# A change to a kernel

A Trainium2 kernel in raw Bass. Each change is traced through the code before it is run; then its result is given, and at the end why.

## The inputs

The reference program's inputs, by name, type and shape:

~~~text
x: float32 [16, 64, 512]
ctx_4096: float32 [16, 64, 512]
pos_BxS2: int32 [16, 64]
mask_BxSxS2_ik0: int32 [16, 64, 64]
mask_1x1xSxS2_ff0: float32 [1, 1, 64, 64]
g_xattn: float32 [2]
g_ffn: float32 [2]
L0_xattn_Wq: float32 [512, 4096]
L0_xattn_Wk: float32 [512, 1024]
L0_xattn_Wv: float32 [512, 1024]
L0_xattn_Wo: float32 [4096, 512]
L0_ffn_gate_w: float32 [16, 512]
L0_ffn_u: float32 [896, 512]
L0_ffn_g: float32 [896, 512]
L0_ffn_d: float32 [512, 896]
L1_xattn_Wq: float32 [4096, 512]
L1_xattn_Wk: float32 [1024, 512]
L1_xattn_Wv: float32 [1024, 512]
L1_xattn_Wo: float32 [512, 4096]
L1_xattn_q_norm_w: float32 [128]
L1_xattn_k_norm_w: float32 [128]
L1_ffn_A: float32 [4, 16, 512]
L1_ffn_B: float32 [4, 512, 16]
L1_ffn_Wr: float32 [4, 512]
~~~

## The kernel

This version passes the check below. Parts that the changes do not touch are left out, as marked.

~~~python
from contextlib import ExitStack
import concourse.bass as bass
import numpy as np
from concourse import mybir
P = 128
B, S, E = 16, 64, 512
T = B * S
NT = T // P
KC = E // P
H, G, D = 32, 8, 128
J = H // G
GB = 4
NB = G // GB
# ... lines 14 to 46 left out
def build(nc, x, ctx_in, pos, mask0, mask1, g_xattn, g_ffn, Wq0, Wk0, Wv0, Wo0, gate_w, up_w, glu_w, down_w,
# ... lines 48 to 60 left out
    with stack:
# ... lines 62 to 72 left out
        kT_dram = nc.dram_tensor("kT_spill", [2, G, P, T], F32, kind="Internal").ap()
        v_hi_dram = nc.dram_tensor("v_hi_spill", [2, G, P, T], F32, kind="Internal").ap()
        v_lo_dram = nc.dram_tensor("v_lo_spill", [2, G, P, T], F32, kind="Internal").ap()
# ... lines 76 to 87 left out
        with ExitStack() as here:
            (wq_raw, wq_hi, wq_lo, wo_raw, wo_hi, wo_lo, kT, v_hi, v_lo, qT, s_sb, p_sb, pT, p_hi, p_lo, o_hi, o_lo,
             mx_a, mx_b, mx_c, sm_a, sm_b, sm_c, p_rec) = alloc(
                here, ("wq_raw", [P, KC, 512], F32), ("wq_hi", [P, KC, J * D], FR), ("wq_lo", [P, KC, J * D], FR),
                ("wo_raw", [P, J, E], F32), ("wo_hi", [P, J, E], FR), ("wo_lo", [P, J, E], FR),
                ("kT", [P, 2, HALF], F32), ("v_hi", [P, NT, D], FR), ("v_lo", [P, NT, D], FR),
# ... lines 94 to 130 left out
        units = 2 * G
        att_signals = {"wq_in": 16 * G, "wo_in": 16 * G, "k_in0": 16 * G, "k_in1": 16 * G, "v_in": 32 * G, "mask_in": 16 * 4 * 2 * PAIRS,
                       "wq_hi": J * G, "wq_lo": J * G, "wo_hi": J * G, "wo_lo": J * G}
# ... lines 134 to 152 left out
        def three(dst, l_hi, l_lo, r_hi, r_lo, first, last):
            nc.tensor.matmul(dst, l_hi, r_hi, start=first, stop=False)
# ... lines 155 to 231 left out
            dve.wait_ge(c["pos_f"], 4)
            dve.wait_ge(c["lane_f"], PC)
            for k in range(PC):
                nc.vector.tensor_scalar(onehot[:, k, :], pos_f[:, :], lane_f[:, k:k + 1], None, ALU.is_equal).then_inc(c["onehot"], 1)
            for i in range(NT):
                dve.wait_ge(c["ctx_hi"], i + 1)
                nc.vector.tensor_tensor(cT_lo[:, :, i * P:(i + 1) * P], ps_h[i % 2].rearrange("p (k t) -> p k t", k=KC),
                                        cT_hi[:, :, i * P:(i + 1) * P].bitcast(F32), ALU.subtract).then_inc(c["ctx_lo"], 1)
        def prep_pe(pe):
            c = prep
            pe.wait_ge(c["ident"], 1)
            for i in range(NT):
                if i % (NT // 2) == 0:
                    pe.wait_ge(c[f"ctx{2 * i // NT}"], 16)
                if i >= 2:
                    pe.wait_ge(c["ctx_lo"], i - 1)
                for k in range(KC):
                    last = nc.tensor.transpose(ps_h[i % 2][:, k * P:(k + 1) * P], c_raw[:, i, k * P:(k + 1) * P], ident[:, :])
                last.then_inc(c["ctx_t"], 1)
            pe.wait_ge(c["onehot"], PC)
            pe.wait_ge(c["rope"], 16)
            for n in range(4):
                kind, h = divmod(n, 2)
                for k in range(PC):
                    last = nc.tensor.matmul(ps_b[n][:, :], rope_sb[:, k, kind * D:(kind + 1) * D],
                                            onehot[:, k, h * HALF:(h + 1) * HALF], start=k == 0, stop=k == PC - 1)
                last.then_inc(c["table_q"], 1)
            for i in range(NT):
                for k in range(PC):
                    last = nc.tensor.matmul(ps_q[i // 4][:, (i % 4) * D:(i % 4 + 1) * D], onehot[:, k, i * P:(i + 1) * P],
                                            rope_sb[:, k, 2 * D:3 * D], start=k == 0, stop=k == PC - 1)
                last.then_inc(c["table_k"], 1)
        def prep_act(act):
            c = prep
            for i in range(NT):
                act.wait_ge(c["ctx_t"], i + 1)
                nc.scalar.activation(cT_hi[:, :, i * P:(i + 1) * P], ps_h[i % 2].rearrange("p (k t) -> p k t", k=KC),
                                     ACT.Copy).then_inc(c["ctx_hi"], 1)
            for n in range(4):
                kind, h = divmod(n, 2)
                act.wait_ge(c["table_q"], n + 1)
                nc.scalar.activation((cos_q, sin_q)[kind][:, h * HALF:(h + 1) * HALF], ps_b[n][:, :], ACT.Copy).then_inc(c["tables"], 1)
            for b in range(2):
                act.wait_ge(c["table_k"], 4 * b + 4)
                nc.scalar.activation(cs_k[:, 4 * b:4 * b + 4, :], ps_q[b].rearrange("p (i d) -> p i d", d=D), ACT.Copy).then_inc(c["tables"], 1)
        def kv_sync_load(sp, cb, b):
            lay, w = divmod(b, 2)
            src = (WK, WV)[w][lay]
            if lay == 0:
                view = src[:, cb * BW:(cb + 1) * BW].rearrange("(k p) c -> p k c", p=P)
            else:
                view = src[cb * BW:(cb + 1) * BW, :].rearrange("(r p) e -> p r e", p=P)
            sp.dma_start(kw_raw[:, w, :, :], view).then_inc(kv[f"raw{w}"], 16)
        def kv_sync_spill(sp, cb, b):
            c = kv
            lay, w = divmod(b, 2)
            if w == 0:
                sp.wait_ge(c[f"k_staged{lay}"], NT * (cb + 1))
                sp.dma_start(kT_dram[lay, cb * GB:(cb + 1) * GB, :, :].rearrange("g p t -> p g t"), kT_st[:, :, :]).then_inc(c["k_spilled"], 16)
            else:
                sp.wait_ge(c["v_hi"], NT * (2 * cb + lay + 1))
                sp.wait_ge(c["v_lo"], NT * (2 * cb + lay + 1))
                for st, dr in ((vs_hi, v_hi_dram), (vs_lo, v_lo_dram)):
                    for g in range(GB):
                        sp.dma_start(dr[lay, cb * GB + g, :, :].rearrange("p (i d) -> p i d", d=D), st[:, :, g * D:(g + 1) * D].bitcast(F32)).then_inc(c["v_spilled"], 16)
        def kv_sync(sp):
            c = kv
            kv_sync_load(sp, 0, 0)
            kv_sync_load(sp, 0, 1)
            prep_sync_late(sp)
            for cb in range(NB):
                for w in range(2):
                    sp.wait_ge(c["w0_hi"], 8 * cb + 4 * w + 4)
                    sp.wait_ge(c["w0_lo"], 8 * cb + 4 * w + 4)
                    kv_sync_load(sp, cb, 2 + w)
                kv_sync_spill(sp, cb, 0)
                kv_sync_spill(sp, cb, 1)
                for w in range(2):
                    if cb + 1 < NB:
                        sp.wait_ge(c["w1_t"], 8 * cb + 4 * w + 4)
# ... lines 312 to 317 stand in the diff
                w = b % 2
# ... lines 319 to 345 stand in the diff
                        pe.wait_ge(c["w0_hi"], 8 * cb + 4 * w + 4)
                        pe.wait_ge(c["w0_lo"], 8 * cb + 4 * w + 4)
                    else:
                        pe.wait_ge(c["w1_hi"], 8 * cb + 4 * w + 4)
# ... lines 350 to 356 stand in the diff
                        else:
                            pe.wait_ge(c[("k_read0", "k_done1")[bb // 2]], NT * cb + ii + 1)
                        for k in range(KC):
                            last = three(ps_q[i % 2][:, :], cT_hi[:, k, i * P:(i + 1) * P], cT_lo[:, k, i * P:(i + 1) * P],
                                         kw_hi[:, w, k, :], kw_lo[:, w, k, :], k == 0, k == KC - 1)
                        last.then_inc(c["tile"], 1)
                        if w == 0 and i >= 1:
                            keys_t(cb, lay, i - 1)
                        if w == 1 and i == 0:
# ... lines 366 to 379 stand in the diff
                        else:
                            act.wait_ge(c["w1_t"], 8 * cb + 4 * w + k + 1)
                            src = ps_b[2 + k % 2][:, :]
# ... lines 383 to 395 stand in the diff
                weights_hi(1)
                for i in range(NT - 1):
                    stage_keys(0, i)
                for i in range(NT):
                    values_hi(0, i)
                    if i == 0:
                        stage_keys(0, NT - 1)
                    if i == 3:
# ... lines 404 to 412 stand in the diff
                    nc.scalar.activation(k_ss[:, 1, :], k_ss[:, 0, :], ACT.Sqrt, bias=eps_ln[:, 0:1], scale=1.0 / D).then_inc(c["k_rms"], 1)
                    if i >= 1:
                        stage_keys(1, i - 1)
                    if i == 3:
                        weights_hi(3)
                for i in range(NT):
# ... lines 419 to 427 stand in the diff
                                            ALU.subtract).then_inc(c["w0_lo"], 1)
                for k in range(KC):
                    weights_lo(0, k)
                for i in range(NT):
                    pool.wait_ge(c["k_read0"], NT * cb + i + 1)
# ... lines 433 to 443 stand in the diff
                        dve.wait_ge(c["w1_hi"], 8 * cb + 4 * w + k + 1)
                        nc.vector.tensor_tensor(kw_lo[:, w, k, :], ps_b[2 + k % 2][:, :], kw_hi[:, w, k, :].bitcast(F32),
                                                ALU.subtract).then_inc(c["w1_lo"], 1)
                def values_lo(lay, i):
                    dve.wait_ge(c["v_hi"], NT * (2 * cb + lay) + i + 1)
                    nc.vector.tensor_tensor(vs_lo[:, i, :], ps_q[i % 2][:, :], vs_hi[:, i, :].bitcast(F32),
# ... lines 450 to 459 stand in the diff
                    cos = cs_k[:, i, 0:h].unsqueeze(1).to_broadcast([P, GB, h])
                    sin = cs_k[:, i, h:D].unsqueeze(1).to_broadcast([P, GB, h])
                    for u in range(2):
                        nc.vector.tensor_tensor(t1[:, :, u, :], key[:, :, u, :], cos, ALU.mult).then_inc(c["k_cos"], 1)
                    nc.vector.scalar_tensor_tensor(t2[:, :, 0, :], key[:, :, 1, :], -1.0, sin, ALU.mult, ALU.mult).then_inc(c["k_cos"], 1)
                    nc.vector.tensor_tensor(t2[:, :, 1, :], key[:, :, 0, :], sin, ALU.mult).then_inc(c["k_read0"], 1)
                for i in range(NT):
                    values_lo(0, i)
                    if i == 3:
                        weights_lo(2)
                for i in range(NT):
                    dve.wait_ge(c["k_sq"], NT * cb + i + 1)
                    nc.vector.tensor_reduce(k_ss[:, 0, :], k_sq[:, 0, :].rearrange("p (g d) -> p g d", g=GB), AX, ALU.add).then_inc(c["k_ssq"], 1)
                    dve.wait_ge(c["k_rms"], NT * cb + i + 1)
                    nc.vector.reciprocal(k_ss[:, 2, :], k_ss[:, 1, :]).then_inc(c["k_rrms"], 1)
                    dve.wait_ge(c["k_rrms"], NT * cb + i + 1)
                    if i < 2:
                        dve.wait_ge(c["k_t"], NT * (2 * cb + 1))
                    else:
                        dve.wait_ge(c["k_t"], NT * (2 * cb + 1) + i - 1)
                    nc.vector.tensor_tensor(k_t1[:, i % 2, :].rearrange("p (g d) -> p g d", g=GB), ps_q[i % 2].rearrange("p (g d) -> p g d", g=GB),
                                            wide(k_ss[:, 2, :], D), ALU.mult).then_inc(c["k_done1"], 1)
                    if i == 3:
# ... lines 483 to 488 stand in the diff
                if lay == 0:
                    view = Wq0.rearrange("(k p) (g n) -> g p k n", p=P, g=G)[g]
                else:
                    view = Wq1.rearrange("(g j p) e -> g p j e", p=P, g=G)[g]
                sp.dma_start(wq_raw[:, :, :], view).then_inc(c["wq_in"], 16)
            def load_wo(g):
                if lay == 0:
                    view = Wo0.rearrange("(g j p) e -> g p j e", p=P, g=G)[g]
                else:
                    view = Wo1.rearrange("(k p) (g n) -> g p k n", p=P, g=G)[g]
                sp.dma_start(wo_raw[:, :, :], view).then_inc(c["wo_in"], 16)
            def load_k(g, h):
                sp.dma_start(kT[:, h, :], kT_dram[lay, g, :, h * HALF:(h + 1) * HALF]).then_inc(c[f"k_in{h}"], 16)
            def load_v(g):
                sp.dma_start(v_hi[:, :, :].bitcast(F32), v_hi_dram[lay, g].rearrange("p (i d) -> p i d", d=D)).then_inc(c["v_in"], 16)
                sp.dma_start(v_lo[:, :, :].bitcast(F32), v_lo_dram[lay, g].rearrange("p (i d) -> p i d", d=D)).then_inc(c["v_in"], 16)
            def wo_split(n):
                sp.wait_ge(*c("wo_hi", 4 * n))
                sp.wait_ge(*c("wo_lo", 4 * n))
            def wq_split(n):
                sp.wait_ge(*c("wq_hi", 4 * n))
                sp.wait_ge(*c("wq_lo", 4 * n))
            if lay == 0:
                sp.wait_ge(kv["k_spilled"], 16 * 2 * NB)
                sp.wait_ge(kv["v_spilled"], 16 * 2 * GB * 2 * NB)
            else:
                sp.wait_ge(moe["x_added"], NT)
            load_wq(0)
            if lay == 0:
                for h in range(2):
                    for par in range(2):
                        for kb in range(2):
                            q0 = par * S + kb * QB
                            for t in range(PAIRS):
                                sp.dma_start(mask_i[q0:q0 + QB, h, t, :, :],
                                             mask0[h * 2 * PAIRS + 2 * t + par, :, kb * QB:(kb + 1) * QB].rearrange("(a q) k -> q a k", q=QB)).then_inc(c["mask_in"], 16)
            else:
                for par in range(2):
                    for kb in range(2):
                        q0 = par * S + kb * QB
                        sp.dma_start(mask1_sb[q0:q0 + QB, :, :],
                                     mask1[0, 0, :, kb * QB:(kb + 1) * QB].rearrange("(a q) k -> q a k", q=QB)).then_inc(c["mask_in"], 16)
                sp.dma_start(qk_in[:, 0:1], q_norm.unsqueeze(1)).then_inc(c["qk_in"], 16)
                sp.dma_start(qk_in[:, 1:2], k_norm.unsqueeze(1)).then_inc(c["qk_in"], 16)
            load_k(0, 0)
            load_k(0, 1)
            load_wo(0)
            load_v(0)
            wq_split(1)
            load_wq(1)
            wq_split(2)
            load_wq(2)
            sp.wait_ge(*c("scored", 1))
            load_k(1, 0)
            def steady(g, wq, k):
                wo_split(g)
                load_wo(g)
                sp.wait_ge(*c("scored", 2 * g))
                load_k(g, 1)
                if wq:
                    wq_split(g + 2)
                    load_wq(g + 2)
                if k:
                    sp.wait_ge(*c("scored", 2 * g + 1))
                    load_k(g + 1, 0)
                sp.wait_ge(*c("o_done", 8 * g))
                load_v(g)
            for g in range(1, G - 2):
                steady(g, True, True)
            steady(G - 2, False, True)
            steady(G - 1, False, False)
# ... lines 560 to 566 stand in the diff
            step(G - 1, 1, True, True, True, False)
            step(G, 0, False, True, True, False)
            step(G, 1, False, False, True, False)
        def att_pe(pe, lay):
            c = att[lay]
            def project(g, h, j):
                n = 4 * (2 * g + h) + j
                if h == 0:
                    ready = 4 * g + (J if lay else j + 1)
                    pe.wait_ge(*c("wq_hi", ready))
                    pe.wait_ge(*c("wq_lo", ready))
                if not (isinstance(g, int) and n < 2):
                    pe.wait_ge(*c("q_rot" if lay else "q_read", n - 1))
                for k in range(KC):
                    last = three(ps_q[j % 2][:, :], wq_hi[:, k, j * D:(j + 1) * D], wq_lo[:, k, j * D:(j + 1) * D],
                                 hT_hi[:, k, h * HALF:(h + 1) * HALF], hT_lo[:, k, h * HALF:(h + 1) * HALF], k == 0, k == KC - 1)
                last.then_inc(c["q_done"], 1)
            def square_sums(u, h):
                pe.wait_ge(*c("q_sq", 4 * u + 4))
                if not (isinstance(u, int) and u == 0):
                    pe.wait_ge(*c("s_scaled", u))
                for t in range(PAIRS):
                    for par in range(2):
                        b = (2 * t + par) * S
                        last = nc.tensor.matmul(ps_s[par * S:(par + 1) * S, t * JS:(t + 1) * JS], ones[:, :], q_sq[:, :, b:b + S],
                                                start=True, stop=True)
                last.then_inc(c["ssq"], 1)
            def score(u, h, g):
                pe.wait_ge(*c("q_rot", 4 * u + 4))
                pe.wait_ge(*c(f"k_in{h}", 16 * (g + 1)))
                if lay:
                    pe.wait_ge(*c("r_ln", u + 1))
                elif not (isinstance(u, int) and u == 0):
                    pe.wait_ge(*c("s_turned", u))
                for t in range(PAIRS):
                    for par in range(2):
                        b = (2 * t + par) * S
                        last = nc.tensor.matmul(ps_s[par * S:(par + 1) * S, t * JS:(t + 1) * JS], kT[:, h, b:b + S], qT[:, h, :, b:b + S],
                                                start=True, stop=True)
                last.then_inc(c["scored"], 1)
            def values(u, h, g):
                pe.wait_ge(*c("p_hi", u + 1))
                pe.wait_ge(*c("p_lo", u + 1))
                pe.wait_ge(*c("v_in", 32 * (g + 1)))
                if not (isinstance(u, int) and u == 0):
                    pe.wait_ge(*c("y_added", 4 * u))
                if lay and h == 0:
                    pe.wait_ge(*c("wo_hi", 4 * g + 4))
                    pe.wait_ge(*c("wo_lo", 4 * g + 4))
                for n in range(4):
                    half, par = divmod(n, 2)
                    rows = slice(par * S, (par + 1) * S)
                    for tt in range(2):
                        t = 2 * half + tt
                        cols = slice(t * JS, (t + 1) * JS)
                        last = three(ps_b[n][:, tt * JS:(tt + 1) * JS], v_hi[rows, h * PAIRS + t, :], v_lo[rows, h * PAIRS + t, :],
                                     p_hi[rows, cols], p_lo[rows, cols], True, True)
                    last.then_inc(c["o_done"], 1)
            def project_out(u, h, g):
                for t in range(PAIRS):
                    if t % 2 == 0:
                        pe.wait_ge(*c("o_hi", 4 * u + t + 2))
                        pe.wait_ge(*c("o_lo", 4 * u + t + 2))
                    if t == 0 and h == 0:
                        pe.wait_ge(*c("wo_hi", 4 * g + 4))
                        pe.wait_ge(*c("wo_lo", 4 * g + 4))
                    for j in range(J):
                        last = three(ps_b[t][:, :], o_hi[:, t, j, :], o_lo[:, t, j, :], wo_hi[:, j, :], wo_lo[:, j, :], j == 0, j == J - 1)
                    last.then_inc(c["y_done"], 1)
            def wo_turn(g):
                pe.wait_ge(*c("wo_in", 16 * (g + 1)))
                if not (isinstance(g, int) and g == 0):
                    pe.wait_ge(*c("y_added", 8 * g))
                for j in range(J):
                    for k in range(KC):
                        last = nc.tensor.transpose(ps_b[j][:, k * P:(k + 1) * P], wo_raw[:, k, j * D:(j + 1) * D], ident[:, :])
                    last.then_inc(c["wo_t"], 1)
            def wq_turn(g, j):
                if j == 0:
                    pe.wait_ge(*c("wq_in", 16 * (g + 1)))
                    if not (isinstance(g, int) and g == 0):
# ... lines 648 to 653 left out
            def step(g, h, do_project, do_score, do_finish, next_wq):
                us, up = 2 * g + h - 1, 2 * g + h - 2
                if do_score and lay:
                    square_sums(us, 1 - h)
                for j in range(J):
                    if do_project:
                        project(g, h, j)
                    if lay and do_finish and h == 0 and j == 1:
                        wo_turn(g - 1)
                if do_score:
                    score(us, 1 - h, g if h else g - 1)
                if lay and next_wq:
                    wq_turn(g + 1, 0)
                    wq_turn(g + 1, 1)
                if do_finish:
                    values(up, h, g - 1)
                if lay and next_wq:
                    wq_turn(g + 1, 2)
                    wq_turn(g + 1, 3)
                if do_finish:
                    project_out(up, h, g - 1)
# ... lines 675 to 678 left out
            att_steps(pe, step)
        def att_act(act, lay):
            c = att[lay]
            def wq_high(g, j):
# ... lines 683 to 685 left out
                else:
                    act.wait_ge(*c("wq_in", 16 * (g + 1)))
                    if not (isinstance(g, int) and g == 0):
# ... lines 689 to 691 left out
            def wo_high(g, j):
# ... lines 693 to 695 left out
                else:
                    act.wait_ge(*c("wo_in", 16 * (g + 1)))
                    if not (isinstance(g, int) and g == 0):
# ... lines 699 to 701 left out
            def queries(u, h, j):
                act.wait_ge(*c("q_done", 4 * u + j + 1))
                if j == 0 and not (isinstance(u, int) and u == 0):
# ... lines 705 to 707 left out
            def norms(u):
# ... lines 709 to 711 left out
                if not (isinstance(u, int) and u == 0):
# ... lines 713 to 717 left out
            def probs_high(u):
                act.wait_ge(*c("p_turned", u + 1))
                if not (isinstance(u, int) and u == 0):
# ... lines 721 to 727 left out
            def step(g, h, do_project, do_score, do_finish, next_wq):
                uq, us, up = 2 * g + h, 2 * g + h - 1, 2 * g + h - 2
                if do_score and lay:
                    norms(us)
                for j in range(J):
                    if do_project and lay:
                        queries(uq, h, j)
                    if do_finish and h == 0 and j == 1:
                        for jj in range(J):
                            wo_high(g - 1, jj)
                if do_finish:
                    probs_high(up)
                if next_wq:
                    for j in range(J if lay == 0 else 2):
                        wq_high(g + 1, j)
                if do_finish:
                    for n in range(4):
                        out_high(up, n)
                if next_wq and lay:
                    for j in range(2, J):
                        wq_high(g + 1, j)
                if do_score:
                    exponentials(us)
# ... lines 751 to 754 left out
            att_steps(act, step)
        def att_pool(pool, lay):
# ... lines 757 to 790 left out
            def step(g, h, do_project, do_score, do_finish, next_wq):
                uq, us, up = 2 * g + h, 2 * g + h - 1, 2 * g + h - 2
                for j in range(J):
                    if do_project and lay == 0:
                        rotate(uq, h, j)
                    if do_finish and j == 1:
                        normalise(up)
                    if do_finish and lay == 0 and h == 0 and j >= 1:
                        for jj in ((0, 1), (2,), (3,))[j - 1]:
                            wo_low(g - 1, jj)
                    if do_finish and j == 2:
                        probs_low(up)
                if do_score:
                    mask(us, 1 - h)
                if next_wq and lay == 0:
                    wq_low(g + 1, 0)
                    wq_low(g + 1, 1)
                if do_score:
                    shift(us)
                if next_wq and lay == 0:
                    wq_low(g + 1, 2)
                    wq_low(g + 1, 3)
# ... lines 813 to 818 left out
            att_steps(pool, step)
        def att_dve(dve, lay):
# ... lines 821 to 828 left out
            def rotate(u, h, j):
                n = 4 * u + j
                dve.wait_ge(*c("q_done", n + 1))
                if not (isinstance(u, int) and n < 2):
# ... lines 833 to 881 left out
            def add_output(u, h, t):
                n = 4 * u + t
                dve.wait_ge(*c("y_done", n + 1))
                if not (isinstance(u, int) and u == 0):
# ... lines 886 to 889 left out
            def step(g, h, do_project, do_score, do_finish, next_wq):
                uq, us, up = 2 * g + h, 2 * g + h - 1, 2 * g + h - 2
                for j in range(J):
                    if do_project and lay == 0:
                        rotate(uq, h, j)
                    if do_finish and j == 0:
                        sums(up)
                    if do_finish and lay and h == 0 and j == 1:
                        for jj in range(J):
                            wo_low(g - 1, jj)
                    if do_finish and j == 2:
                        turn_probs(up)
                if do_score:
                    turn_scores(us, 1 - h)
                if next_wq and lay:
                    wq_low(g + 1, 0)
                    wq_low(g + 1, 1)
                if do_finish:
                    out_low(up, 0)
                    out_low(up, 1)
                if do_score:
                    maxima(us)
                if do_finish:
                    out_low(up, 2)
                    out_low(up, 3)
                if next_wq and lay:
                    wq_low(g + 1, 2)
                    wq_low(g + 1, 3)
                if do_finish:
                    for t in range(PAIRS):
                        add_output(up, h, t)
# ... lines 921 to 930 left out
            att_steps(dve, step)
        def moe_sync(sp):
            c = moe
            sp.wait_ge(*att[0]("y_added", 2 * G * PAIRS))
# ... lines 935 to 948 left out
        def moe_pe(pe):
            c = moe
            for m, (w, n) in enumerate(turns):
# ... lines 952 to 955 left out
                for k in range(KC):
                    if w == "r":
                        last = nc.tensor.transpose(ps_b[m % 2][:, k * P:k * P + NX], r_raw[:, k * P:(k + 1) * P], ident[0:NX, 0:NX])
                    elif w == "d":
# ... lines 960 to 977 left out
            def up(i, r, half):
# ... lines 979 to 981 left out
                if not (isinstance(i, int) and i == 0):
# ... lines 983 to 988 left out
            def hidden_t(i):
                pe.wait_ge(c["hid"], 2 * i + 2)
                if not (isinstance(i, int) and i == 0):
# ... lines 992 to 995 left out
            def down(i, r):
                pe.wait_ge(c["hdT_lo"], 2 * i + 2)
                if not (isinstance(i, int) and i < 2):
# ... lines 999 to 1013 left out
            with pe.Fori(1, NT // 2 - 1) as m:
# ... lines 1015 to 1019 left out
        def moe_act(act):
# ... lines 1021 to 1030 left out
            def silu(i, half):
                act.wait_ge(c["g_done"], 2 * i + half + 1)
                if not (isinstance(i, int) and i == 0):
                    act.wait_ge(c["gu"], 2 * i + half - 1)
                nc.scalar.activation(sg[:, half, :], ps_q[half][:, 0:FH], ACT.Silu, bias=zero_b[:, 0:1]).then_inc(c["silu"], 1)
            def tokens(i, r):
                if not (isinstance(i, int) and i < 2):
                    act.wait_ge(c["u_done"], 2 * i - 2)
                nc.scalar.activation(f_hi[:, r, :, :], hT_hi[:, :, bass.ts(i, P)].bitcast(F32), ACT.Copy).then_inc(c["f_hi"], 1)
            def hidden_hi(i):
                for b, (n0, n1) in enumerate(((0, 4), (4, FT))):
                    act.wait_ge(c["hid_t"], i + 1)
                    if not (isinstance(i, int) and i == 0):
# ... lines 1044 to 1057 left out
            with act.Fori(1, NT // 2 - 1) as m:
# ... lines 1059 to 1062 left out
        def moe_pool(pool):
            c = moe
            pool.wait_ge(*att[0]("y_added", 2 * G * PAIRS))
            nc.gpsimd.memset(x_top[:, :, :], -1.0).then_inc(c["top_clear"], 1)
            def tokens(i, r):
                if not (isinstance(i, int) and i < 2):
                    pool.wait_ge(c["u_done"], 2 * i - 2)
                nc.gpsimd.tensor_copy(f_lo[:, r, :, :], hT_lo[:, :, bass.ts(i, P)].bitcast(F32)).then_inc(c["f_lo"], 1)
            def weigh(i, half):
                pool.wait_ge(c["gu"], 2 * i + half + 1)
                if not (isinstance(i, int) and i == 0):
# ... lines 1074 to 1089 left out
            with pool.Fori(1, NT // 2 - 1) as m:
# ... lines 1091 to 1093 left out
        def moe_dve(dve):
            c = moe
            dve.wait_ge(*att[0]("y_added", 2 * G * PAIRS))
# ... lines 1097 to 1130 left out
            def gated(i, half):
                dve.wait_ge(c["silu"], 2 * i + half + 1)
                dve.wait_ge(c["u_done"], 2 * i + half + 1)
                if not (isinstance(i, int) and i == 0):
# ... lines 1135 to 1155 left out
            with dve.Fori(1, NT // 2 - 1) as m:
# ... lines 1157 to 1161 left out
        def lora_sync(sp):
            c = lora
            sp.wait_ge(*att[1]("y_added", 2 * G * PAIRS))
# ... lines 1165 to 1224 left out
        def lora_dve(dve):
# ... lines 1226 to 1228 left out
            dve.wait_ge(*att[1]("y_added", 2 * G * PAIRS))
# ... lines 1230 to 1324 left out
        def _(dve):
# ... lines 1326 to 1330 left out
            ln_stats_dve(dve, lns[1], lambda i: att[0]("y_added", 2 * (G - 1) * PAIRS + i + 1))
# ... lines 1332 to 1336 left out
            ln_stats_dve(dve, lns[3], lambda i: att[1]("y_added", 2 * (G - 1) * PAIRS + i + 1))
# ... lines 1338 to 1358 left out
~~~

## The check

Each version is built for the chip and then run in the instruction-level simulator with its race detector on. The run must end, and the outputs must be finite and agree with the reference within bounds. A version can fail by a data race, a semaphore race, a deadlock, NaN or inf, wrong values, a read of memory that it has not written, or a refusal by the build. The simulator fills memory that was never written with NaN and refuses most reads of bytes that still belong to an earlier tile.

## Change 1, to the kernel above

~~~diff
--- before.py
+++ after.py
@@ -312,6 +312,12 @@
                         kv_sync_load(sp, cb + 1, w)
                 kv_sync_spill(sp, cb, 2)
                 kv_sync_spill(sp, cb, 3)
+        def first(cb):
+            return isinstance(cb, int)
+        def column_blocks(eng, columns):
+            columns(0)
+            with eng.Fori(1, NB) as cb:
+                columns(cb)
         def kv_pe(pe):
             c = kv
             def weights_t(cb, b):
@@ -319,27 +325,25 @@
                 pe.wait_ge(c[f"raw{w}"], 16 * (2 * cb + 2))
                 for k in range(KC):
                     n = 8 * cb + 4 * w + k
-                    if b == 2 and k < 2:
-                        pe.wait_ge(c["w1_lo"], 8 * cb)
-                    else:
-                        pe.wait_ge(c["w1_lo"], n - 1)
+                    if not (first(cb) and n < 2):
+                        pe.wait_ge(c["w1_lo"], n - 1 if k >= 2 or b == 3 else 8 * cb)
                     for r in range(KC):
                         last = nc.tensor.transpose(ps_b[2 + k % 2][:, r * P:(r + 1) * P], kw_raw[:, w, r, k * P:(k + 1) * P], ident[:, :])
                     last.then_inc(c["w1_t"], 1)
             def keys_t(cb, lay, i):
                 pe.wait_ge(c[f"k_done{lay}"], NT * cb + i + 1)
-                if lay == 0 and i < 2:
+                if i >= 2:
+                    pe.wait_ge(c[f"k_staged{lay}"], NT * cb + i - 1)
+                elif lay:
+                    pe.wait_ge(c["k_staged0"], NT * (cb + 1))
+                elif not first(cb):
                     pe.wait_ge(c["k_staged1"], NT * cb)
-                elif i < 2:
-                    pe.wait_ge(c["k_staged0"], NT * (cb + 1))
-                else:
-                    pe.wait_ge(c[f"k_staged{lay}"], NT * cb + i - 1)
                 for g in range(GB):
                     last = nc.tensor.transpose(ps_b[i % 2][:, g * P:(g + 1) * P], k_t1[:, i % 2, g * D:(g + 1) * D], ident[:, :])
                 last.then_inc(c["k_t"], 1)
             pe.wait_ge(prep["ctx_lo"], NT)
             pe.wait_ge(prep["tables"], 6)
-            with pe.Fori(0, NB) as cb:
+            def columns(cb):
                 for b in range(4):
                     lay, w = divmod(b, 2)
                     if lay == 0:
@@ -350,7 +354,9 @@
                         pe.wait_ge(c["w1_lo"], 8 * cb + 4 * w + 4)
                     for i in range(NT):
                         bb, ii = (b, i - 2) if i >= 2 else (b - 1, NT - 2 + i)
-                        if bb < 0:
+                        if bb < 0 and first(cb):
+                            pass
+                        elif bb < 0:
                             pe.wait_ge(c["v_lo"], 2 * NT * cb)
                         elif bb % 2:
                             pe.wait_ge(c["v_lo"], NT * (2 * cb + bb // 2) + ii + 1)
@@ -366,14 +372,16 @@
                             keys_t(cb, lay, NT - 1)
                         if i == 3 and b in (1, 2):
                             weights_t(cb, b + 1)
+            column_blocks(pe, columns)
         def kv_act(act):
             c = kv
-            with act.Fori(0, NB) as cb:
+            def columns(cb):
                 def weights_hi(b):
                     lay, w = divmod(b, 2)
                     if lay == 0:
                         act.wait_ge(c[f"raw{w}"], 16 * (2 * cb + 1))
-                        act.wait_ge(c["tile"], 4 * NT * cb)
+                        if not first(cb):
+                            act.wait_ge(c["tile"], 4 * NT * cb)
                     for k in range(KC):
                         if lay == 0:
                             src = kw_raw[:, w, k, :]
@@ -383,13 +391,13 @@
                         nc.scalar.activation(kw_hi[:, w, k, :], src, ACT.Copy).then_inc(c[f"w{lay}_hi"], 1)
                 def stage_keys(lay, i):
                     act.wait_ge(c["k_t"], NT * (2 * cb + lay) + i + 1)
-                    if i == 0:
+                    if i == 0 and not (first(cb) and lay == 0):
                         act.wait_ge(c["k_spilled"], 16 * (2 * cb + lay))
                     nc.scalar.activation(kT_st[:, :, i * P:(i + 1) * P], ps_b[i % 2].rearrange("p (g t) -> p g t", g=GB),
                                          ACT.Copy).then_inc(c[f"k_staged{lay}"], 1)
                 def values_hi(lay, i):
                     act.wait_ge(c["tile"], NT * (4 * cb + 2 * lay + 1) + i + 1)
-                    if i == 0:
+                    if i == 0 and not (first(cb) and lay == 0):
                         act.wait_ge(c["v_spilled"], 16 * 2 * GB * (2 * cb + lay))
                     nc.scalar.activation(vs_hi[:, i, :], ps_q[i % 2][:, :], ACT.Copy).then_inc(c["v_hi"], 1)
                 weights_hi(0)
@@ -404,9 +412,7 @@
                         weights_hi(2)
                 for i in range(NT):
                     act.wait_ge(c["tile"], NT * (4 * cb + 2) + i + 1)
-                    if i == 0:
-                        act.wait_ge(c["k_ssq"], NT * cb)
-                    else:
+                    if not (first(cb) and i == 0):
                         act.wait_ge(c["k_ssq"], NT * cb + i)
                     nc.scalar.activation(k_sq[:, 0, :], ps_q[i % 2][:, :], ACT.Square).then_inc(c["k_sq"], 1)
                     act.wait_ge(c["k_ssq"], NT * cb + i + 1)
@@ -419,9 +425,10 @@
                     values_hi(1, i)
                     if i == 0:
                         stage_keys(1, NT - 1)
+            column_blocks(act, columns)
         def kv_pool(pool):
             c = kv
-            with pool.Fori(0, NB) as cb:
+            def columns(cb):
                 def weights_lo(w, k):
                     pool.wait_ge(c["w0_hi"], 8 * cb + 4 * w + k + 1)
                     nc.gpsimd.tensor_tensor(kw_lo[:, w, k, :], kw_raw[:, w, k, :], kw_hi[:, w, k, :].bitcast(F32),
@@ -433,11 +440,12 @@
                     nc.gpsimd.tensor_tensor(k_t1[:, i % 2, :], k_t1[:, i % 2, :], k_t2[:, i % 2, :], ALU.add).then_inc(c["k_done0"], 1)
                     if i < KC:
                         weights_lo(1, i)
+            column_blocks(pool, columns)
         def kv_dve(dve):
             c = kv
             h = D // 2
             dve.wait_ge(prep["tables"], 6)
-            with dve.Fori(0, NB) as cb:
+            def columns(cb):
                 def weights_lo(b):
                     w = b % 2
                     for k in range(KC):
@@ -450,10 +458,10 @@
                                             ALU.subtract).then_inc(c["v_lo"], 1)
                 for i in range(NT):
                     dve.wait_ge(c["tile"], NT * 4 * cb + i + 1)
-                    if i < 2:
+                    if i >= 2:
+                        dve.wait_ge(c["k_t"], NT * 2 * cb + i - 1)
+                    elif not first(cb):
                         dve.wait_ge(c["k_t"], NT * 2 * cb)
-                    else:
-                        dve.wait_ge(c["k_t"], NT * 2 * cb + i - 1)
                     key = ps_q[i % 2].rearrange("p (g u d) -> p g u d", g=GB, u=2)
                     t1 = k_t1[:, i % 2, :].rearrange("p (g u d) -> p g u d", g=GB, u=2)
                     t2 = k_t2[:, i % 2, :].rearrange("p (g u d) -> p g u d", g=GB, u=2)
@@ -483,6 +491,7 @@
                         weights_lo(3)
                 for i in range(NT):
                     values_lo(1, i)
+            column_blocks(dve, columns)
         def att_sync(sp, lay):
             c = att[lay]
             def load_wq(g):
@@ -560,7 +569,9 @@
         def att_steps(eng, step):
             step(0, 0, True, False, False, False)
             step(0, 1, True, True, False, True)
-            with eng.Fori(1, G - 1) as g:
+            step(1, 0, True, True, True, False)
+            step(1, 1, True, True, True, True)
+            with eng.Fori(2, G - 1) as g:
                 step(g, 0, True, True, True, False)
                 step(g, 1, True, True, True, True)
             step(G - 1, 0, True, True, True, False)
~~~

### Trace

1. The diff, hunk by hunk.
- Hunk 1 adds `first(cb)` (true for a Python int) and `column_blocks`, which emits `columns(0)` statically and then `Fori(1, NB)`. NB = 8 // 4 = 2, so the loop has one trip, cb = 1.
- Hunk 2 (`kv_pe`): rewrites the `w1_lo` wait in `weights_t` (banks `ps_b[2]`, `ps_b[3]`), the `k_staged` waits in `keys_t` (`ps_b[0]`, `ps_b[1]`), and turns the loop into `columns`.
- Hunk 3: drops the `v_lo` wait before `ps_q[i % 2]` for bb < 0, cb = 0.
- Hunk 4: calls `column_blocks(pe, ...)`; `kv_act` drops the `tile` wait in `weights_hi` for cb = 0.
- Hunk 5: drops the `k_spilled` and `v_spilled` waits for cb = 0, lay = 0 (`kT_st`, `vs_hi`).
- Hunk 6: merges the `k_ssq` waits before the write of `k_sq`.
- Hunks 7 and 8: peel ACT, POOL and DVE loops.
- Hunks 9 and 10: reorder the DVE `k_t` waits (`k_t1`, `k_t2`); call `column_blocks(dve, ...)`.
- Hunk 11: `att_steps` peels g = 1; the loop becomes `Fori(2, G - 1)`.

2. `weights_t`. Calls come from `weights_t(cb, b + 1)` with b in (1, 2), so the argument is 2 or 3 and w is 0 or 1; n = 8cb + 4w + k.
- cb = 0, b = 2: k = 0, 1 give n = 0, 1; old wait `w1_lo >= 0`, now skipped. k = 2, 3 give n - 1 = 1, 2 in both versions.
- cb = 0, b = 3: n = 4..7, no skip, waits 3, 4, 5, 6, as before.
- cb = 1 (loop variable): `first(cb)` is false, so `n < 2` is short-circuited and never evaluated on the loop variable. The conditional `k >= 2 or b == 3` uses Python ints only. b = 2: waits 8, 8, 9, 10. b = 3: n = 12..15, waits 11..14. These match the old values.
Does skipping expose `ps_b[2]`, `ps_b[3]` at their first use in this phase? Their earlier reader is the `cos_q`/`sin_q` copy in `prep_act`, which increments `tables`; `pe.wait_ge(prep["tables"], 6)` stays ahead of `columns(0)` and covers all six copies.

3. `keys_t`. Old: lay 0, i < 2 waits `k_staged1 >= NT*cb`; lay 1, i < 2 waits `k_staged0 >= NT*(cb+1)`; otherwise `k_staged{lay} >= NT*cb + i - 1`. New, with NT = 8:
- cb = 0, lay 0: i = 0, 1 no wait (old value 0); i = 2 waits 1; i = 7 waits 6.
- cb = 0, lay 1: i = 0, 1 wait `k_staged0 >= 8`; i = 2..7 wait `k_staged1` 1..6.
- cb = 1, lay 0: i = 0, 1 wait `k_staged1 >= 8`, the last reads of `ps_b[0]`, `ps_b[1]` by `stage_keys(1, 6)` and `stage_keys(1, 7)`; i = 7 waits `k_staged0 >= 14`.
- cb = 1, lay 1: i < 2 waits `k_staged0 >= 16`.
Only the zero threshold disappeared, and the first write to these banks again follows the `tables` wait.

4. The tile loop on PE. bb < 0 occurs only for b = 0, i = 0, 1. For cb = 0 the old wait was `v_lo >= 0`. For cb = 1 the wait remains `v_lo >= 16`, the count after both `values_lo` loops of cb = 0, which protects `ps_q[0]`, `ps_q[1]`. For cb = 0, the earlier readers of `ps_q` are the `cs_k` copies, the fifth and sixth increments of `tables`. The `elif bb % 2` and `else` branches are reached as before: the `pass` arm catches bb = -1 first, so `-1 % 2` is never taken.

5. ACT waits.
- `weights_hi`, lay 0: `tile >= 32*cb` was 0 for cb = 0; for cb = 1 it stays 32, after every matmul of cb = 0 has read `kw_hi`. The `raw{w} >= 16*(2cb+1)` wait remains: 16, then 48.
- `stage_keys`, i = 0: thresholds 16*(2cb + lay) are 0 (dropped), 16, 32, 48. The precedence `not (first(cb) and lay == 0)` keeps (0, 1). Each spill of `kT_st` increments 16, total 64 = `16 * 2 * NB` in `att_sync`, consistent.
- `values_hi`, i = 0: 128*(2cb + lay) gives 0 (dropped), 128, 256, 384. Each V spill issues 2 × 4 DMAs of 16 = 128; total 512 = `16 * 2 * GB * 2 * NB`.
- `k_ssq`: old i = 0 waits NT*cb, which equals NT*cb + 0. New: (0, 0) skipped; (0, 1) waits 1; (1, 0) waits 8; (1, 7) waits 15. The write of `k_sq[:, 0, :]` still follows the previous `tensor_reduce`.

6. DVE and POOL. DVE `k_t` waits: cb = 0, i < 2 skipped (old 0); i = 2 waits 1; cb = 1, i < 2 waits 16, i = 7 waits 22, protecting `k_t1` against the transposes. Does `k_t2` lose cover? Its reader is the POOL add, which increments `k_done0`, awaited by `keys_t` before `k_t` rises; that chain is unchanged. POOL loses no wait.

7. Can a removed zero wait have ordered anything? A wait for `>= 0` is met with no increment, so it ties to no producer. The Trainium skill, VectorE: DVE Perf Modes, lists the hang case of two SBUF inputs starting in different quadrants; the first DVE instructions after the removed wait read `key` from PSUM and `cos` from SBUF, one SBUF input, so that case does not arise. The transition from the static block into the loop keeps each engine's instruction sequence and every increment: `tile` reaches 64, `k_t` 32, `v_lo` 32 as before.

8. The `column_blocks` calls. Each sits after its `columns` definition at function level, once per engine: PE, ACT, POOL, DVE. Nested helpers close over the parameter `cb`. `kv_sync` already loops in Python and is untouched. No new buffer, operand or semaphore appears.

9. `att_steps`, g = 1 static. Sequence: (0,0), (0,1), (1,0), (1,1), loop g = 2..6, then g = 7 and 8: the same steps with the same flags. The risk is guards of the form `isinstance(...)`, now evaluated with ints.
- `project(1, 0, j)`: n = 8..11; `n < 2` false, waits 7..10 kept. h = 1: n = 12..15.
- `score`, `square_sums`: us = 1, 2; u != 0, waits kept.
- `values(up=0)` at step (1,0): skips the `y_added` wait, which for lay 0 is a zero wait. For lay 0, up = 1 waits 4.
- `wo_turn(0)`: skips its `y_added` wait.
- `wq_turn(2, ·)`, `wq_high(2, ·)`: g != 0, kept.
- DVE `rotate`: uq = 2, 3, n = 8..15, kept.
- `wo_high(0)`, `probs_high(0)`, `add_output(0)` and `norms`: guards for index 0 now fire where the index was formerly a loop expression. The waits under them are left out of the listing. The guards name index 0, the first use of that unit; in `values` the threshold there is 0 for lay 0.
- `out_high`, `normalise`, `sums`, `turn_probs` and others are left out.
Slices such as `h * PAIRS + t` depend on static h; g enters only wait values in the printed PE code.

10. Cross-phase cover for `values(0)`: `ps_b[n]` is first written there in the attention phase for lay 0. The old wait was zero-valued, so ordering against earlier users rested on `p_hi`, `p_lo` and `v_in`, all retained; `v_in` follows `k_spilled >= 64`, after the last `stage_keys` read.

11. Weighing. Every printed wait that vanished had threshold 0; every nonzero threshold is reproduced for cb = 0 and cb = 1, and the attention steps run in the same order. The riskiest new access is the static cb = 0 write of `ps_q` and `ps_b` with no `kv` wait, closed by `pe.wait_ge(prep["tables"], 6)`. Residual doubt lies in the unprinted guarded waits and the one-trip loop. The forecast is a pass.

Verdict before the run: it passes the check (chance of passing: 88 in 100).

### Result

The version failed with a data race.

~~~text
PsumBankConflict: PSUM bank conflict (core 0): PE WRITE(ps_q0) and the earlier DVE READ(ps_q0) both use PSUM bank 0, partitions 0-31, and nothing orders them: the earlier instruction is DVE instruction #115 and engine PE is only synchronized with DVE instructions through #114.
Prior Instruction I-7300 : DVE TensorTensor wait:S[kv_v_hi]>=15 out=[dt.float32r@vs_lo_set+3072:[[4096, 128], [1, 512]]] in=[dt.float32@ps_q0_set:[[512, 128], [1, 512]], dt.float32@vs_hi_set+3072:[[4096, 128], [1, 512]]] op=AluOpType.subtract  update:S[kv_v_lo]++1
Current Instruction I-2788 :  PE Matmult wait:S[kv_w0_lo]>=12 out=[dt.float32@ps_q0_set:[[512, 128], [1, 512]]] in=[dt.float32r@kw_hi_set:[[4096, 128], [1, 512]], dt.float32r@cT_hi_set:[[4096, 128], [1, 128]]] start_tensor_calc=True stop_tensor_calc=False tile_size=(128, 128) tile_position=(0, 0) 
~~~

## Trying a fix

The DVE read waits `v_hi >= 15` at offset 3072, so it is `values_lo(1, 6)` of cb = 0, instruction #115. The PE write waits `w0_lo >= 12`, so it is the first matmul of b = 0, i = 0, cb = 1. The code would put `v_lo >= 16` directly before it, but the matmul carries the older `w0_lo` wait, and PE knows DVE only through #114, the `v_lo >= 14` of b = 3, i = 7. The `pass` arm was therefore taken at cb = 1. Likely the one-trip `Fori(1, NB)` hands over a plain int, which the added `return isinstance(cb, int)` accepts. The helper must also demand cb == 0. Mending it there restores the same lost waits on `k_staged1`, `tile`, `k_spilled`, `v_spilled`, `k_ssq` and `k_t`.

~~~diff
--- before.py
+++ after.py
@@ -314,5 +314,5 @@
                 kv_sync_spill(sp, cb, 3)
         def first(cb):
-            return isinstance(cb, int)
+            return isinstance(cb, int) and cb == 0
         def column_blocks(eng, columns):
             columns(0)
~~~

At cb = 1 every guard now emits its wait, whether the value is an int or a loop variable: `v_lo >= 16` covers #115 and #116, and `k_t >= 16` and `tile >= 32` return too. At cb = 0 only zero thresholds stay skipped. No count or buffer changes. The remaining risk is a fault in left-out attention guards at the static g = 1, but static steps at G - 1 and G already passed, and printed guards test the index. A pass is expected. Chance of passing: 93 in 100.

The patched version passed the check.

The run confirms that demanding cb == 0 in `first` closes the reported race, and that the restored counts are met. It also shows that the one-trip `Fori(1, NB)` hands over a value that `isinstance(cb, int)` accepts: the added test alters `first` only for an int other than 0, so with a loop variable the patched program would have been the same as the failing one. The patched version was not run on a chip. The patch cures the fault and adds no order beyond the passing kernel's: at cb = 0 the zero waits stay out. The peeled first block and the static g = 1 steps are both kept, and no other printed place needs mending.

## Why change 1 failed

The rule that decides the case comes from the Trainium skill, PSUM — Partial Sum Buffer: accesses by two engines to one bank and quadrant must be ordered by a semaphore, and the hardware does not arbitrate between them. Before the change, PE waited for `v_lo >= 2 * NT * cb` on every trip, whatever the type of `cb`, so the last readers of both `ps_q` banks were covered. A chip is exposed too: by that page an overlap raises a collision error and the reader mostly gets wrong data.

The trace in hindsight. Step 2 went wrong: "cb = 1 (loop variable): `first(cb)` is false". It assumed a one-trip `Fori` yields a non-int, although step 1 had noted the single trip and step 11 listed it only as a doubt. The printed code gave a warning: the older guards pair the type with a value, as in `isinstance(u, int) and u == 0`, while `first` does not. Running cb = 1 with `first` true would have exposed the dropped waits.

Step 4's "For cb = 1 the wait remains `v_lo >= 16`" is false and is the reported fault. By the same guard, cb = 1 also lost `k_staged1 >= 8` (step 3), `tile >= 32`, `k_spilled >= 32`, `v_spilled >= 256`, `k_ssq >= 8` (step 5) and `k_t >= 16` (step 6). Step 2's thresholds survive only because n ≥ 8. Step 11's "Every printed wait that vanished had threshold 0" is false, and so is its claim that every nonzero threshold is reproduced for cb = 1. Step 3's "Only the zero threshold disappeared" falls with it. Apart from the fault, step 9 wrongly lists `norms` among the guards that newly fire for index 0: at g = 1 it is called with us = 1 and 2. The patched version passed with the static g = 1 steps in place.

To carry over. When a change peels the first trip off a `Fori` and skips waits under an `isinstance(cb, int)` test, count the trips left. If one remains, trace it with the guard true, or confirm that the guard also tests the value.
